# A change to a kernel

A Trainium2 kernel in raw Bass. Each change is traced through the code before it is run; then its result is given, and at the end why.

## The inputs

From the reference program:

~~~python
kernel_name = 'mk_adj_resnorm_d4_adj_r2_aa1e63'
~~~

The reference program's inputs, by name, type and shape:

~~~text
x: float32 [2048, 256]
adj: float32 [2048, 2048]
L0_gnn_W: float32 [8, 256, 32]
L0_gnn_b: float32 [8, 32]
L1_gnn_W: float32 [256, 1024]
L1_gnn_a: float32 [4, 512, 1]
L2_gnn_W1: float32 [512, 256]
L2_gnn_b1: float32 [256]
L2_gnn_W2: float32 [512, 256]
L2_gnn_b2: float32 [256]
L3_gnn_W: float32 [256, 256]
~~~

## The kernel

This version passes the check below. Parts that the changes do not touch are left out, as marked.

~~~python
import math
from contextlib import ExitStack
import concourse.bass as bass
from concourse import mybir
def graph_stack(nc, x_in, adj_in, w0_in, b0_in, w1_in, a_in, w2a_in, b1_in, w2b_in, b2_in, w3_in, out):
    F32, F16, BF16 = mybir.dt.float32, mybir.dt.float16, mybir.dt.bfloat16
    ALU, ACT, AX = mybir.AluOpType, mybir.ActivationFunctionType, mybir.AxisListType
    P = 128
    N, D = x_in.shape
    T = N // P
    H, A2 = a_in.shape[0], a_in.shape[1]
    K2 = D // P
    KI = 2 * K2 * P
    R = 4
    CH = 2 * R * P
    BANKS = CH // P
    SLOTS = 4
    GROUPS = (N // CH) * H
    STEPS = GROUPS * T
    PW = D + 2
    WS = 64.0
    LCAP = 6 * math.log(2.0)
    SLOPE = 0.01
    EPS = 1e-5
    AHEAD = 3
    FRONT = 192
    POOL_LOWS = 6
    NL = 16
    LW = N // (NL // 2)
    JH = T // 2
    FIRST_LOADS = (0, 2, 1, 3)
    FIRST_CASTS = 5
    ctx = ExitStack()
    with ctx:
        def sb(name, shape, dt):
            return ctx.enter_context(nc.sbuf_tensor(name, shape, dt))
        def sem(name):
            return ctx.enter_context(nc.semaphore(name))
# ... lines 39 to 54 left out
        mv = sb("mv", [P, R, 2], F32)
# ... lines 56 to 83 left out
        ps = ctx.enter_context(nc.psum_tensor("ps", [P, 8, 512], F32))
        s_dram = nc.dram_tensor("s_scratch", [H, N], F32, kind="Internal").ap()
        def part(base, words, dt, text, **kw):
            v = base[:, words[0]:words[1]]
            if dt is not F32:
                v = v.bitcast(dt)
            return v.rearrange(text, **kw) if text else v
        LOW = D + 8
        PSET = T * (LOW + D) // 2
# ... lines 93 to 95 left out
        STAGES = 4
        SW = JH * LW
# ... lines 98 to 102 left out
        VW = T * H * PW // 2
        val = [part(arena, (s * VW, (s + 1) * VW), F16, "p (t h f) -> p t h f", t=T, h=H) for s in range(2)]
        a_flat = ring_a[:, :, :].rearrange("p a c -> p (a c)")
        xs = part(a_flat, (0, R * D), F16, "p (s q f) -> p s q f", s=R, q=2)
# ... lines 107 to 111 left out
        SROWS = H * T
# ... lines 113 to 116 left out
        xt = ring_hl[:, :, :, :].rearrange("p a b c -> p (a b c)").rearrange("p (t c) -> p t c", t=T)
# ... lines 118 to 123 left out
        s_id0, s_id, s_one, s_nh = sem("s_id0"), sem("s_id"), sem("s_one"), sem("s_nh")
        s_wh, s_wl = sem("s_wh"), sem("s_wl")
        s_prod, s_wa, s_wah, s_was = sem("s_prod"), sem("s_wa"), sem("s_wah"), sem("s_was")
        s_xb = sem("s_xb")
        s_hi, s_lo = sem("s_hi"), sem("s_lo")
        s_t, s_xt = sem("s_t"), sem("s_xt")
        s_td = sem("s_td")
        s_tc = [sem(f"s_tc{i}") for i in range(2)]
        s_accp, s_sump, s_vp = sem("s_accp"), sem("s_sump"), sem("s_vp")
        s_w, s_ph, s_c = sem("s_w"), sem("s_ph"), sem("s_c")
        s_acc, s_sum = sem("s_acc"), sem("s_sum")
        s_deg, s_degp, s_dis, s_disw = sem("s_deg"), sem("s_degp"), sem("s_dis"), sem("s_disw")
        s_u, s_v, s_h = sem("s_u"), sem("s_v"), sem("s_h")
        s_stat, s_aggr, s_ve, s_rstd, s_norm = (sem(n) for n in ("s_stat", "s_aggr", "s_ve", "s_rstd", "s_norm"))
# ... lines 138 to 146 left out
        s_mm = sem("s_mm")
        s_z = sem("s_z")
        s_rd, s_ev, s_add = sem("s_rd"), sem("s_ev"), sem("s_add")
        s_out = sem("s_out")
        def tiles(eng, lo, hi, body):
            t = lo
            while t % R and t < hi:
                body(t, t % R)
                t += 1
            if hi - t > R:
                with eng.Fori(t // R, hi // R) as r:
                    for u in range(R):
                        body(r * R + u, u)
            else:
                for u in range(t, hi):
                    body(u, u % R)
        def groups(eng, body, after):
            body(0, 0, 0)
            with eng.Fori(0, H - 1) as c:
                body(c * 2 + 1, c, 1)
                body(c * 2 + 2, c + 1, 0)
            body(GROUPS - 1, H - 1, 1)
            after(GROUPS - 1)
        def x_loaded(t):
            return ld_x[t // R + 1 if t else 0], 16
        def cast_done(n):
            if n < FIRST_CASTS or n == FIRST_CASTS + 1:
                return s_cast, (FIRST_LOADS.index(n) if n < STAGES else min(n, FIRST_CASTS)) + 1
            return s_cast_act, max(n - FIRST_CASTS, 1)
        def cast_of(n):
            src = stage[:, n % STAGES, :].rearrange("p (j w) -> p j w", j=JH)
            return adj[:, (n % 2) * JH:(n % 2 + 1) * JH, (n // 2) * LW:(n // 2 + 1) * LW], src
        EARLY = T - R - 1
        def by_pe(k, t):
            return t if k == 0 else T + (k - 3) * (T - EARLY) + t - EARLY
        def turned(k, t):
            return s_tc[t % 2], 16 * ((k - 1) * T // 2 + t // 2 + 1)
        def prep_bank(k, u):
            return ps[:, 4 + u if k == 2 else 6 + u % 2, :]
        def by_dma(k, t):
            return 16 * ((k - 3) * EARLY + t + 1)
        at = bass.ds
        block = ctx.enter_context(nc.Block())
        @block.sync
        def _(sp):
            xr = x_in.rearrange("(t p) d -> p t d", p=P)
            sp.dma_start(x[:, 0, :], xr[:, 0, :]).then_inc(ld_x[0], 16)
# ... lines 194 to 198 left out
            def load_adj(n):
                if n >= STAGES:
                    sp.wait_ge(*cast_done(n - STAGES))
                sp.dma_start(stage[:, n % STAGES, :], adj_n[n]).then_inc(ld_adj[n % STAGES], 16)
# ... lines 203 to 216 left out
            for t in range(T):
                if t >= 2:
                    sp.wait_ge(*turned(1, t - 2))
                sp.wait_ge(s_lo, T + t + 1)
                sp.dma_start_transpose(xt[:, t, :].rearrange("p (c i) -> p c i", c=2 * K2),
                                       xg[:, t % BANKS, :, :].rearrange("p q f -> p (q f)")).then_inc(s_tc[t % 2], 16)
            sp.wait_ge(s_cap, 1)
            sp.dma_start(s_dram.rearrange("h (t p) -> (h t) p", p=P), srow).then_inc(s_srow, 16)
            sp.wait_ge(s_srow, 16)
            def load_rho(h, q):
                sp.dma_start(rho[:, q, :], s_dram[at(h, 1), q * CH:(q + 1) * CH].partition_broadcast(P))\
                  .then_inc(ld_rho[q], 16)
            load_rho(0, 0)
            load_rho(0, 1)
            with sp.Fori(1, H) as h:
                for q in range(2):
                    sp.wait_ge(s_a, h * (2 * T) + (q - 1) * T)
                    load_rho(h, q)
            for t in range(T):
                if t >= 2:
                    sp.wait_ge(*turned(2, t - 2))
                if t % R == 0:
                    if t // R < SLOTS - 1:
                        sp.wait_ge(s_mm, (GROUPS - 1) * (T - 1) + T - SLOTS + t // R + 1)
                    else:
                        sp.wait_ge(s_z, GROUPS * BANKS)
                sp.wait_ge(s_lo, 2 * T + t + 1)
                sp.dma_start_transpose(xt[:, t, :].rearrange("p (c i) -> p c i", c=2 * K2),
                                       xs[:, t % R, :, :].rearrange("p q f -> p (q f)")).then_inc(s_tc[t % 2], 16)
            for k in (3, 4):
                sp.wait_ge(s_w, k * T)
                for t in range(EARLY):
                    sp.wait_ge(s_lo, k * T + t + 1)
                    sp.dma_start_transpose(xt[:, t, :].rearrange("p (c i) -> p c i", c=2 * K2),
                                           xs[:, t % R, :, :].rearrange("p q f -> p (q f)")).then_inc(s_td, 16)
                    sp.wait_ge(s_td, by_dma(k, t))
            def store(t, u):
                sp.wait_ge(s_norm, t + (3 * T + 1))
                sp.dma_start(out.rearrange("(t p) d -> t p d", p=P)[at(t, 1)].rearrange("a p d -> p (a d)"),
                             x[:, at(t, 1), :].rearrange("p a d -> p (a d)")).then_inc(s_out, 16)
            tiles(sp, 0, T, store)
            sp.wait_ge(s_out, 16 * T)
        LAST_BANKS = [*range(R, BANKS), *range(R)]
        prep_w = {0: w0, 2: w2a, 3: w2b, 4: w3}
        def tile_of(buf, t):
            return buf[:, at(t, 1), :].rearrange("p a f -> p (a f)")
        @block.scalar
        def _(act):
            act.dma_start(w0f, w0_in.rearrange("(k p) h e -> p k (h e)", p=P)).then_inc(ld_w0, 16)
            def w0_hi():
                act.wait_ge(ld_w0, 16)
                nc.scalar.activation(w0[:, 0, :, :], w0f, ACT.Copy, scale=WS).then_inc(s_wh, 1)
            def split_hi(k, t, u, src, ready):
                ready(act)
                if k == 2 and t >= R:
                    act.wait_ge(*turned(2, t - R))
                elif k == 0 and t >= R:
                    act.wait_ge(s_t, t - R + 1)
                nc.scalar.activation(xs[:, u, 0, :], tile_of(src, t), ACT.Copy).then_inc(s_hi, 1)
            def take_t(k, t, u):
                act.wait_ge(s_t, by_pe(k, t) + 1)
                nc.scalar.activation(tile_of(xt, t), tbank[u % 2], ACT.Copy).then_inc(s_xt, 1)
            def take_p(k, t, u):
                act.wait_ge(s_w, t + (k * T + 1))
                b = prep_bank(k, u)
                dst = pset[k % 2][:, at(t, 1), 0:D].rearrange("p a f -> p (a f)")
                src = b[:, D:2 * D] if k in (2, 3) else b[:, 0:D]
                if k == 4:
                    nc.scalar.activation(tile_of(own, t), src, ACT.Copy, scale=dis2w[:, at(t, 1)])
                nc.scalar.activation(dst, src, ACT.Copy, scale=disw[:, at(t, 1)] if k == 4 else 1 / WS)\
                  .then_inc(s_ph, 1)
            def joint(k, src, ready, between={}):
                for t in range(AHEAD if k == 0 else 0):
                    split_hi(k, t, t, src, lambda e: ready(e, t))
                    if k == 0 and t == 0:
                        w0_hi()
                for t in range(1 + AHEAD - 1, T + AHEAD + 1):
                    if t < T:
                        split_hi(k, t, t % R, src, lambda e: ready(e, t))
                    if t - AHEAD < T and k == 0:
                        take_t(k, t - AHEAD, (t - AHEAD) % R)
                    if t - AHEAD > 0:
                        take_p(k, t - AHEAD - 1, (t - AHEAD - 1) % R)
                    if t - AHEAD in between:
                        between[t - AHEAD]()
            def lagged(k):
                def one(t, u):
                    take_t(k, t, u)
                    take_p(k, t, u)
                tiles(act, EARLY, T, one)
            def w1_hi(kk):
                act.wait_ge(ld_w1, 16)
                ins = nc.scalar.activation(w1[:, 0, kk, :], w1ff[:, kk, :], ACT.Copy, scale=WS)
                if kk == K2 - 1:
                    ins.then_inc(s_wh, 1)
            joint(0, x, lambda e, t: e.wait_ge(*x_loaded(t)), {11: lambda: w1_hi(0), 12: lambda: w1_hi(1)})
            act.wait_ge(s_w, T)
            for n, bi in enumerate((b1_in, b2_in)):
                act.dma_start(b12[:, n, :], bi.rearrange("(a n) -> a n", a=1).partition_broadcast(P)).then_inc(ld_b12, 16)
            def cast_n(n):
                act.wait_ge(ld_adj[n % STAGES], (n // STAGES + 1) * 16)
                nc.scalar.activation(*cast_of(n), ACT.Copy).then_inc(s_cast_act, 1)
# ... lines 319 to 324 left out
            nc.scalar.activation(w3[:, 0, :, :], w3f, ACT.Copy, scale=WS).then_inc(s_wh, 1)
            act.wait_ge(s_wa, 4 * K2)
            nc.scalar.activation(was[:, 0], wa[:, :, :, :], ACT.Copy, scale=WS).then_inc(s_wah, 1)
            for n in range(FIRST_CASTS + 2, NL):
                cast_n(n)
            def rho_exp(h, q):
                act.wait_ge(ld_rho[q], (h + 1) * 16)
                nc.scalar.activation(rho[:, q, :], rho[:, q, :], ACT.Exp, scale=-(1 - SLOPE),
                                     bias=capv[:, :]).then_inc(s_rx, 1)
            def value_hi(t, u):
                for half in range(2):
                    act.wait_ge(s_ht, t * 2 + (half + 1))
                    nc.scalar.activation(
                        val[0][:, at(t, 1), 2 * half:2 * half + 2, 0:D].rearrange("p a h f -> p (a h) f"),
                        ps[:, 2 * u + half, :].rearrange("p (h f) -> p h f", h=2), ACT.Copy, scale=1 / WS)\
                      .then_inc(s_yh, 1)
# ... lines 341 to 343 left out
            act.wait_ge(s_wl, 4)
            nc.scalar.activation(srow, ps[0:SROWS, 7, 0:P], ACT.Copy).then_inc(s_sr, 1)
            tiles(act, R - 1, T - 2 * R, value_hi)
            act.wait_ge(s_wl, 5)
# ... lines 348 to 352 left out
            def exp_adj(p, h, q, jt):
                if not (isinstance(p, int) and p == 0 and jt < SLOTS):
                    act.wait_ge(s_al, p * T + (jt + 1 - SLOTS))
                act.wait_ge(s_shift, H)
                nc.scalar.activation(ring_a[:, jt % SLOTS, :], adj[:, jt, q * CH:(q + 1) * CH], ACT.Exp,
                                     bias=shift[:, at(h, 1), jt]).then_inc(s_e, 1)
            def att_hi(p, jt):
                act.wait_ge(s_a, p * T + (jt + 1))
                if jt > 3:
                    act.wait_ge(s_mm, p * (T - 1) + (jt - 3))
                elif isinstance(p, int) and p == 0:
                    act.wait_ge(s_ht, 2 * R * (jt + 1))
                elif jt == 3:
                    act.wait_ge(s_z, p * BANKS)
                else:
                    act.wait_ge(s_mm, p * (T - 1) + (jt - 2))
                nc.scalar.activation(ring_hl[:, jt % SLOTS, 0], ring_a[:, jt % SLOTS], ACT.Copy).then_inc(s_ah, 1)
            ahead = {T - 8: [(exp_adj, (0, 0, 0, 0)), (exp_adj, (0, 0, 0, 1))], T - 6: [(att_hi, (0, 0))],
                     T - 5: [(exp_adj, (0, 0, 0, 2))], T - 4: [(att_hi, (0, 1))], T - 3: [(exp_adj, (0, 0, 0, 3))],
# ... lines 372 to 376 left out
            def scale_attention(p):
                for b in range(BANKS):
                    act.wait_ge(s_rd, p * BANKS + (b + 1))
                    nc.scalar.activation(y[:, b, :], ps[:, b, 0:D], ACT.Copy, scale=rden[:, b:b + 1]).then_inc(s_ev, 1)
            def group(p, h, q):
                first = isinstance(p, int) and p == 0
                for jt in range(T):
# ... lines 384 to 396 left out
                    if jt == T - 1 and isinstance(p, int) and p == GROUPS - 1:
                        act.wait_ge(s_al, STEPS - SLOTS + 1)
                        for t in range(AHEAD):
                            split_hi(2, t, t, x, lambda e: e.wait_ge(s_norm, t + (T + 1)))
            groups(act, group, lambda p: att_hi(p, T - 1))
            joint(2, x, lambda e, t: e.wait_ge(s_norm, t + (T + 1)))
            for k in (3, 4):
                tiles(act, 0, EARLY - EARLY % R, lambda t, u: take_p(k, t, u))
                for t in range(EARLY - EARLY % R, EARLY):
                    take_p(k, t, t % R)
                lagged(k)
        @block.tensor
        def _(pe):
            def transpose(k, t, u):
                pe.wait_ge(s_lo, t + (k * T + 1))
                if not (isinstance(t, int) and k == 0 and t < 2):
                    pe.wait_ge(s_xt, by_pe(k, t) - 1)
                for c in range(2 * K2):
                    ins = nc.tensor.transpose(tbank[u % 2][:, c * P:(c + 1) * P],
                                              xs[:, u, c // K2, (c % K2) * P:(c % K2 + 1) * P], ident[:, :])
                ins.then_inc(s_t, 1)
            TERMS = [(0, 0), (0, 1), (1, 0)]
            def project(k, t, u):
                if k == 0 and isinstance(t, int) and t == 0:
                    pe.wait_ge(s_wl, 1)
                if k in (1, 2):
                    pe.wait_ge(*turned(k, t))
                elif k > 2 and not (isinstance(t, int) and t >= EARLY):
                    pe.wait_ge(s_td, by_dma(k, t))
                else:
                    pe.wait_ge(s_xt, by_pe(k, t) + 1)
                if k == 2 and t < R:
                    pe.wait_ge(s_ev, BANKS * (GROUPS - 1) + 1 + t)
                elif k == 2:
                    pe.wait_ge(s_c, t + (k * T + 1 - R))
                elif k != 1 and not (isinstance(t, int) and k == 0 and t < 2):
                    pe.wait_ge(s_c, t + (k * T - 1))
                xtt = tile_of(xt, t)
                bank = prep_bank(k, u)
                def xpart(a, kk):
                    return xtt[:, (a * K2 + kk) * P:(a * K2 + kk + 1) * P]
                steps = [(a, b, kk) for kk in range(K2) for a, b in TERMS]
                if k == 1:
                    for n, (a, b, kk) in enumerate(steps):
                        ins = nc.tensor.matmul(sd_bank[:, t, :], xpart(a, kk),
                                               was[:, b, kk, :, :].rearrange("p s h -> p (s h)"),
                                               start=(n == 0), stop=(n == len(steps) - 1))
                    ins.then_inc(s_w, 1)
                    return
                w = prep_w[k]
                width = w.shape[3]
                for n, (a, b, kk) in enumerate(steps):
                    ins = nc.tensor.matmul(bank[:, 0:width], xpart(a, kk), w[:, b, kk, :],
                                           start=(n == 0), stop=(n == len(steps) - 1))
                ins.then_inc(s_w, 1)
            def agg_step(a, k, it, bank, j, done):
                width = D + 1 if a == 0 else D
                pp = pset[k % 2]
                lhs = adj[:, j, at(it * P, P)]
                nc.tensor.matmul(ps[:, bank, 0:width], lhs, pp[:, j, 0:width], start=(j == 0), stop=False)
                ins = nc.tensor.matmul(ps[:, bank, 0:D], lhs, pp[:, j, LOW:LOW + D], start=False, stop=(j == T - 1))
                if done:
                    ins.then_inc(s_acc, 1)
            def group0(a, k, js):
                if 0 in js and len(js) > 1:
                    order = [(j, it) for it in range(R) for j in js]
                else:
                    order = [(j, it) for j in js for it in range(R)]
                for n, (j, it) in enumerate(order):
                    if n < len(js) or it == 0:
                        pe.wait_ge(s_c, k * T + j + 1)
                    if j == 0 and a > 0:
                        pe.wait_ge(s_sum, (a - 1) * T + T - R + it + 1)
                    agg_step(a, k, it, it, j, j == T - 1)
            def joint(k, a, due, ready=lambda j: None):
                if k == 0:
                    transpose(k, 0, 0)
                j = 0
                for t in range(T):
                    if t + 1 < T and k == 0:
                        transpose(k, t + 1, (t + 1) % R)
                    project(k, t, t % R)
                    while j < due(t):
                        ready(j)
                        group0(a, k, [j])
                        j += 1
                while j < T:
                    group0(a, k, [j])
                    j += 1
            def last_tile():
                pe.wait_ge(s_sum, 4 * T - R)
                for b, lo, hi, done in ((R - 1, 0, FRONT, s_accp), (R, FRONT, D, s_acc)):
                    for j in range(T):
                        lhs = adj[:, j, (T - 1) * P:T * P]
                        for half, first in ((0, j == 0), (1, False)):
                            ins = nc.tensor.matmul(ps[:, b, lo:hi], lhs,
                                                   pset[0][:, j, LOW * half + lo:LOW * half + hi],
                                                   start=first, stop=(half == 1 and j == T - 1))
                    ins.then_inc(done, 1)
            def rest(a, knext, ready):
                k = (0, 2, 3, 4)[a]
                def one(t, u):
                    pe.wait_ge(s_sum, t + (a * T - R + 1))
                    prep = knext is not None and not (isinstance(t, int) and t == R)
                    for j in range(T):
                        if j % JH == 0:
                            ready(t, u, j // JH)
                        if j == T - 2 and prep:
                            project(knext, t - R - 1, (u - 1) % R)
                        agg_step(a, k, t, u, j, j == T - 1)
                one(R, 0)
                tiles(pe, R + 1, T if a < 3 else T - R, one)
                if a == 3:
                    for t in range(T - R, T - 1):
                        one(t, t % R)
                    last_tile()
            def tail(k, a):
                e = T - R
                plan = [([], e - 1, None), ([0, 1, 2], e, e - 1), ([3, 4], e + 1, e), ([5, 6], e + 2, e + 1),
                        ([7, 8], e + 3, e + 2), ([9, 10], None, e + 3), (list(range(11, T)), None, None)]
                for js, tt, tp in plan:
                    group0(a, k, js)
                    if tt is not None:
                        transpose(k, tt, tt % R)
                    if tp is not None:
                        project(k, tp, tp % R)
            pe.wait_ge(s_id, 1)
            def columns_cast(j):
                if j == 0:
                    pe.wait_ge(s_one, 1)
                if j % JH == 0:
                    pe.wait_ge(*cast_done(STAGES // 2 + j // JH))
            joint(0, 0, lambda t: 2 * (t + 1 - T) + T - 1, columns_cast)
            def cast_ready(t, u, half):
                if isinstance(t, int):
                    pe.wait_ge(*cast_done(t - u % 2 + half))
                else:
                    pe.wait_ge(s_cast_act, t + (half - u % 2 - FIRST_CASTS))
            rest(0, None, cast_ready)
            def values_half(t, u, half):
                xtt = tile_of(xt, t)
                if not (isinstance(t, int) and t < R):
                    pe.wait_ge(s_yl, t * 2 + (half + 1 - 2 * R))
                steps = [(a, b, kk) for kk in range(K2) for a, b in TERMS]
                for n, (a, b, kk) in enumerate(steps):
                    ins = nc.tensor.matmul(ps[:, 2 * u + half, :], xtt[:, (a * K2 + kk) * P:(a * K2 + kk + 1) * P],
                                           w1[:, b, kk, half * 512:(half + 1) * 512],
                                           start=(n == 0), stop=(n == len(steps) - 1))
                ins.then_inc(s_ht, 1)
            def values(t, u):
                for half in range(2):
                    values_half(t, u, half)
# ... lines 549 to 567 left out
            def group(p, h, q):
                first = isinstance(p, int) and p == 0
                for jt in range(T):
                    pe.wait_ge(s_al, p * T + (jt + 1))
                    for b in range(BANKS):
# ... lines 573 to 586 left out
                        if jt == T - 1:
                            ins.then_inc(s_z, 1)
                    if jt < T - 1:
                        ins.then_inc(s_mm, 1)
            group(0, 0, 0)
            with pe.Fori(0, H - 1) as c:
# ... lines 593 to 596 left out
            def attention_read(j):
                if j == 0:
                    pe.wait_ge(s_ev, BANKS * GROUPS)
            joint(2, 1, lambda t: t - 1, attention_read)
            rest(1, 3, lambda *_: None)
# ... lines 602 to 606 left out
        def _(dve):
            def cast_n(n):
                dve.wait_ge(ld_adj[n % STAGES], (n // STAGES + 1) * 16)
                nc.vector.tensor_copy(*cast_of(n)).then_inc(s_cast, 1)
            def split_lo(k, t, u, src):
                dve.wait_ge(s_hi, t + (k * T + 1))
                nc.vector.tensor_sub(xs[:, u, 1, :], tile_of(src, t), xs[:, u, 0, :]).then_inc(s_lo, 1)
            def take(k, t, u):
                b = prep_bank(k, u)
                dve.wait_ge(s_ph, t + ((k - (k > 1)) * T + 1))
                hi = pset[k % 2][:, at(t, 1), 0:D].rearrange("p a f -> p (a f)")
                lo = pset[k % 2][:, at(t, 1), LOW:LOW + D].rearrange("p a f -> p (a f)")
                ot = tile_of(own, t)
                if k in (2, 3):
                    nc.vector.scalar_tensor_tensor(ot, b[:, 0:D], 1 / WS, b12[:, k - 2, :],
                                                   op0=ALU.mult, op1=ALU.add)
                src = b[:, D:2 * D] if k in (2, 3) else b[:, 0:D]
                nc.vector.scalar_tensor_tensor(lo, src, disw[:, at(t, 1)] if k == 4 else 1 / WS, hi,
                                               op0=ALU.mult, op1=ALU.subtract).then_inc(s_c, 1)
            def hold(s, value):
                dve.wait_ge(s, value)
                nc.vector.memset(held[:, :], 0.0)
            def statistics(l, slot):
                nc.vector.bn_stats(stat[:, slot, :], x[:, l - T, :]).then_inc(s_stat, 1)
                hold(s_stat, l + 1)
                nc.vector.bn_aggr(mv[:, slot, :], stat[:, slot, :]).then_inc(s_aggr, 1)
            def normalise(l, slot, xt_, src):
                dve.wait_ge(s_rstd, l + 1)
                nc.vector.tensor_scalar(xt_, src, mv[:, slot, 0:1], rstd[:, slot:slot + 1],
                                        ALU.subtract, ALU.mult).then_inc(s_norm, 1)
            def stages(a, k, t, u):
                q, l = t + a * T, t + (a - 2) * T
                acc, xt_, ot, ht_, tot = ps[:, u, 0:D], tile_of(x, t), tile_of(own, t), tile_of(hid, t), total[:, u, :]
                def first():
                    if a == 0 and isinstance(t, int) and t == 0:
                        dve.wait_ge(s_xb, T)
                    dve.wait_ge(s_acc, q + 1)
                    if a == 0:
                        nc.vector.tensor_copy(deg[:, at(t, 1)], ps[:, u, D:D + 1]).then_inc(s_deg, 1)
                        nc.vector.tensor_tensor(tot, acc, xt_, ALU.add).then_inc(s_sum, 1)
                    elif a == 3:
                        nc.vector.scalar_tensor_tensor(ot, acc, dis[:, at(t, 1)], ot, op0=ALU.mult, op1=ALU.add)\
                          .then_inc(s_sum, 1)
                    else:
                        nc.vector.tensor_tensor(ht_ if a == 1 else ot, acc, ot, ALU.add).then_inc(s_sum, 1)
                def relu():
                    dve.wait_ge(s_sum, q + 1)
                    if a == 1:
                        nc.vector.tensor_scalar(ht_, ht_, 0.0, None, ALU.max).then_inc(s_h, 1)
                    elif a == 2:
                        nc.vector.scalar_tensor_tensor(ot, ot, 0.0, ht_, op0=ALU.max, op1=ALU.add).then_inc(s_u, 1)
                def residual():
                    if a == 2:
                        dve.wait_ge(s_u, t + 1)
                    else:
                        dve.wait_ge(s_sum, q + 1)
                    nc.vector.scalar_tensor_tensor(tot, ot, 0.0, xt_, op0=ALU.max, op1=ALU.add).then_inc(s_v, 1)
                def stats():
                    if a == 0:
                        dve.wait_ge(s_sum, q + 1)
                    else:
                        dve.wait_ge(s_v, l + 1)
                    nc.vector.bn_stats(stat[:, u, :], tot).then_inc(s_stat, 1)
                def aggregate_stats():
                    hold(s_stat, q + 1)
                    nc.vector.bn_aggr(mv[:, u, :], stat[:, u, :]).then_inc(s_aggr, 1)
# ... lines 673 to 678 left out
                    out_ += [stats, aggregate_stats]
                late_ = [lambda: normalise(q, u, xt_, tot)] if a != 1 else []
                def split():
                    if k == 1:
                        if t >= BANKS:
                            dve.wait_ge(*turned(1, t - BANKS))
                    elif k == 3 and isinstance(t, int) and t < R:
                        dve.wait_ge(*turned(2, t + T - R))
                    elif isinstance(t, int) and (t < R or t >= EARLY + R):
                        dve.wait_ge(s_t, by_pe(*((k, t - R) if t >= R else (k - 1, t + T - R))) + 1)
                    else:
                        dve.wait_ge(s_td, by_dma(k, t - R))
                    if a == 1:
                        dve.wait_ge(s_h, t + 1)
                        nc.vector.tensor_scalar(xs[:, u, 0, :], ht_, 0.0, None, ALU.max).then_inc(s_hi, 1)
                    else:
                        to = xg[:, t % BANKS, 0, :] if k == 1 else xs[:, u, 0, :]
                        nc.vector.tensor_scalar(to, tot, mv[:, u, 0:1], rstd[:, u:u + 1],
# ... lines 697 to 700 left out
            def first_sums(a, k):
# ... lines 702 to 707 left out
                    line[0]()
                rows = len(lines[0])
                for s in range(1, rows + 1):
                    for t in (1, 2):
                        if 1 <= s - (t - 1) < rows:
                            lines[t][s - (t - 1)]()
                for n, st in enumerate(lines[3][1:]):
                    if n + 1 == len(lines[3]) - len(stages(a, k, 3, 3)[1]) and k is not None:
                        take(k, 0, 0)
                    st()
            def last_sums():
                t, u = T - 1, R - 1
                for st in stages(3, None, t - 1, u - 1)[1]:
                    st()
                for n, (lo, hi) in enumerate(((0, FRONT), (FRONT, D))):
                    s_done, s_s, s_r = ((s_accp, s_sump, s_vp), (s_acc, s_sum, s_v))[n]
                    dve.wait_ge(s_done, (1, 4 * T)[n])
                    ot, tot = own[:, t, lo:hi], total[:, u, lo:hi]
                    nc.vector.scalar_tensor_tensor(ot, ps[:, u + n, lo:hi], dis[:, t:t + 1], ot,
                                                   op0=ALU.mult, op1=ALU.add).then_inc(s_s, 1)
                    dve.wait_ge(s_s, (1, 4 * T)[n])
                    nc.vector.scalar_tensor_tensor(tot, ot, 0.0, x[:, t, lo:hi], op0=ALU.max, op1=ALU.add)\
                      .then_inc(s_r, 1)
                    dve.wait_ge(s_r, (1, 2 * T)[n])
                    ins = nc.vector.bn_stats(stat_end[:, n, :], tot)
                ins.then_inc(s_stat, 1)
                hold(s_stat, 4 * T)
                nc.vector.bn_aggr(mv[:, u, :], stat_end[:, :, :]).then_inc(s_aggr, 1)
            def other_sums(a, k, fill={}):
                def one(t, u):
                    early, late_ = stages(a, k, t, u)[0], stages(a, k, t - 1, (u - 1) % R)[1]
                    if isinstance(t, int) and t == R:
                        late_ = []
                    if k is not None and k > 1 and not (isinstance(t, int) and t == R):
                        late_.append(lambda: take(k, t - R, u))
                    if isinstance(t, int) and t in fill:
                        late_.append(fill[t])
                    for n in range(max(len(early), len(late_))):
                        for st in early[n:n + 1] + late_[n:n + 1]:
                            st()
                peeled = T - R if k == 1 else 1
                for t in range(R, R + peeled):
                    one(t, t % R)
                tiles(dve, R + peeled, T if k is not None else T - R, one)
                if k is None:
                    for t in range(T - R, T - 1):
                        one(t, t % R)
                    last_sums()
                for st in stages(a, k, T - 1, R - 1)[1]:
                    st()
                if k is not None and k > 1:
                    for t in range(T - R, T):
                        take(k, t, t % R)
            def sum_products(n):
                dve.wait_ge(s_prod, n + 1)
                heads = slice(2 * (n % 2), 2 * (n % 2) + 2)
                nc.vector.reduce_sum(wa[:, n // 4, n // 2 % 2, heads], prod[:, heads], axis=AX.X).then_inc(s_wa, 1)
            CAST, SUM = cast_n, sum_products
            between = {5: [(CAST, 0)], 7: [(CAST, 2)], 9: [(CAST, 1)], 11: [(CAST, 3)], 12: [(SUM, 0)],
                       13: [(SUM, 1), (SUM, 2)], 14: [(SUM, 3), (CAST, 4), (SUM, 4)], 15: [(SUM, 5)],
                       16: [(SUM, 6)]}
            for t in range(T + AHEAD + 1):
# ... lines 770 to 778 left out
                for step, n in between.get(t - AHEAD, []):
                    step(n)
            def weight_lo(n, buf, src, halves=range(K2)):
                dve.wait_ge(s_wh, n + 1)
                for kk in halves:
                    hi, lo = buf[:, 0, kk, :], buf[:, 1, kk, :]
                    if n in (2, 3):
                        hi, lo = (v.rearrange("p (s f) -> p s f", s=2) for v in (hi, lo))
                    ins = nc.vector.scalar_tensor_tensor(lo, src[:, kk], WS, hi, op0=ALU.mult, op1=ALU.subtract)
                if kk == K2 - 1:
                    ins.then_inc(s_wl, 1)
            def was_lo():
                dve.wait_ge(s_wah, 1)
                nc.vector.scalar_tensor_tensor(was[:, 1], wa[:, :, :, :], WS, was[:, 0],
                                               op0=ALU.mult, op1=ALU.subtract).then_inc(s_was, 1)
# ... lines 794 to 809 left out
            def value_lo(t, u):
                for half in range(2):
                    dve.wait_ge(s_yh, t * 2 + (half + 1))
                    hi, lo = (val[s][:, at(t, 1), 2 * half:2 * half + 2, 0:D].rearrange("p a h f -> p (a h) f")
                              for s in range(2))
                    nc.vector.scalar_tensor_tensor(lo, ps[:, 2 * u + half, :].rearrange("p (h f) -> p h f", h=2),
                                                   1 / WS, hi, op0=ALU.mult, op1=ALU.subtract).then_inc(s_yl, 1)
            value_lo(0, 0)
            nc.vector.memset(val[0][:, :, :, D], float(H)).then_inc(s_ones, 1)
            value_lo(1, 1)
            dve.wait_ge(s_w, 2 * T)
            nc.vector.tensor_scalar(sd[:, :, :, :].rearrange("p s h t -> p t (s h)"), sd_bank, 1 / WS, None,
                                    ALU.mult).then_inc(s_c, T)
# ... lines 823 to 825 left out
            dve.wait_ge(s_dmb, 1)
            nc.vector.tensor_scalar(bias_b[:, :], dmb[:, :], -SLOPE, None, ALU.mult).then_inc(s_bias, 1)
            nc.vector.tensor_scalar(bias_g[:, :], dmb[:, :], -(1 - SLOPE), LCAP, ALU.mult, ALU.add).then_inc(s_bias, 1)
            dve.wait_ge(s_bias, 2)
# ... lines 830 to 838 left out
            dve.wait_ge(s_sr, 1)
            nc.vector.tensor_scalar(srow, srow, dcol[0:SROWS, :], 0.0, ALU.add, ALU.max).then_inc(s_cap, 1)
            value_lo(R - 1, R - 1)
            tiles(dve, R, T - 2 * R, value_lo)
            dve.wait_ge(s_gam, H)
            def weights(p, h, q, jt):
                if jt == 0:
                    dve.wait_ge(s_rx, p + 1)
                dve.wait_ge(s_e, p * T + (jt + 1))
                a = ring_a[:, jt % SLOTS, :]
                nc.vector.scalar_tensor_tensor(a, rho[:, q, :], gam[:, at(h, 1), jt], a, op0=ALU.max, op1=ALU.mult)\
                  .then_inc(s_a, 1)
            def att_lo(p, jt):
                dve.wait_ge(s_ah, p * T + (jt + 1))
                nc.vector.tensor_sub(ring_hl[:, jt % SLOTS, 1], ring_a[:, jt % SLOTS], ring_hl[:, jt % SLOTS, 0])\
                  .then_inc(s_al, 1)
# ... lines 855 to 861 left out
            def invert_sums(p, banks):
                for b in banks:
                    dve.wait_ge(s_z, p * BANKS + (b + 1))
                    nc.vector.reciprocal(rden[:, b:b + 1], ps[:, b, D:D + 1]).then_inc(s_rd, 1)
            def take_attention(p, q, banks=range(BANKS)):
                for n in range(BANKS + 1):
                    if n < BANKS:
                        b = banks[n]
                        dve.wait_ge(s_z, p * BANKS + (n + 1))
                        nc.vector.reciprocal(rden[:, b:b + 1], ps[:, b, D:D + 1]).then_inc(s_rd, 1)
                    if n == 0:
                        continue
# ... lines 874 to 878 left out
            def chunk_statistics(q, it):
                if it == 0:
                    dve.wait_ge(s_add, 32 * (GROUPS - 1))
                if it == BANKS:
                    dve.wait_ge(s_ev, BANKS * GROUPS)
                statistics(T + it, it % R)
            def chunk_normalise(it):
                normalise(T + it, it % R, x[:, it, :], x[:, it, :])
# ... lines 887 to 903 left out
            def end(p):
                att_lo(p, T - 1)
                take_attention(p, 1, LAST_BANKS)
# ... lines 907 to 945 left out
            def add_b0(t, u):
                pool.wait_ge(s_lo, t + 1)
                nc.gpsimd.tensor_tensor(tile_of(x, t), tile_of(x, t), bias0, ALU.add).then_inc(s_xb, 1)
# ... lines 949 to 957 left out
            def inv_std(l, slot):
                pool.wait_ge(s_aggr, l + 1)
                nc.gpsimd.tensor_tensor(veps[:, slot:slot + 1], mv[:, slot, 1:2], epsv[:, :], ALU.add).then_inc(s_ve, 1)
                pool.wait_ge(s_ve, l + 1)
                nc.gpsimd.tensor_tensor(rstd[:, slot:slot + 1], veps[:, slot:slot + 1], neghalf[:, 0:1], ALU.pow)\
                  .then_inc(s_rstd, 1)
            def prep_lo(k, t, u, src):
                pool.wait_ge(s_hi, t + (k * T + 1))
                to = xg[:, t % BANKS] if k == 1 else xs[:, u]
                nc.gpsimd.tensor_sub(to[:, 1, :], tile_of(src, t), to[:, 0, :]).then_inc(s_lo, 1)
# ... lines 968 to 991 left out
            def norm_and_last_lo(t, u):
                inv_std(t + 2 * T, u)
                prep_lo(4, t, u, x)
            tiles(pool, 0, T, norm_and_last_lo)
            tiles(pool, 3 * T, 4 * T, inv_std)
_ORDER = ["x", "adj", "L0_gnn_W", "L0_gnn_b", "L1_gnn_W", "L1_gnn_a", "L2_gnn_W1", "L2_gnn_b1", "L2_gnn_W2",
          "L2_gnn_b2", "L3_gnn_W"]
def kernel(**inputs):
# ... lines 1000 to 1013 left out
    for k in _ORDER:
        a = np.ascontiguousarray(host[k])
        arrays[f"in_{k}"] = a
        args.append(nc.dram_tensor(f"in_{k}", a.shape, _mybir.dt.from_np(a.dtype), kind="ExternalInput").ap())
    args.append(nc.dram_tensor("out_x", host["x"].shape, _mybir.dt.float32, kind="ExternalOutput").ap())
# ... lines 1019 to 1022 left out
~~~

## The check

Each version is built for the chip and then run in the instruction-level simulator with its race detector on. The run must end, and the outputs must be finite and agree with the reference within bounds. A version can fail by a data race, a semaphore race, a deadlock, NaN or inf, wrong values, a read of memory that it has not written, or a refusal by the build. The simulator fills memory that was never written with NaN and refuses most reads of bytes that still belong to an earlier tile. The race detector takes semaphore waits and drains, with what follows from them, as order. Queue order serves between TensorE's matmuls and transposes, except in the row-tile case below; on another engine it does not order a compute instruction's write after an earlier compute instruction's read, whatever the distance. It also counts as data races, when nothing orders them, two engines on one PSUM bank and 32-partition quadrant, reads included; two matmuls from different row tiles of one tiling mode into one bank and quadrant; and two Pool instructions in which different Q7 cores both read or both write the same 16 partitions, the cores being counted from each operand's start partition. A wait on an engine's compute instruction covers its earlier compute instructions. Most reads of SBUF or PSUM bytes last written under another tensor's name are refused, padding included.

## Change 1, to the kernel above

~~~diff
--- before.py
+++ after.py
@@ -127,7 +127,6 @@
         s_xb = sem("s_xb")
         s_hi, s_lo = sem("s_hi"), sem("s_lo")
         s_t, s_xt = sem("s_t"), sem("s_xt")
-        s_td = sem("s_td")
         s_tc = [sem(f"s_tc{i}") for i in range(2)]
         s_accp, s_sump, s_vp = sem("s_accp"), sem("s_sump"), sem("s_vp")
         s_w, s_ph, s_c = sem("s_w"), sem("s_ph"), sem("s_c")
@@ -176,15 +175,15 @@
         def cast_of(n):
             src = stage[:, n % STAGES, :].rearrange("p (j w) -> p j w", j=JH)
             return adj[:, (n % 2) * JH:(n % 2 + 1) * JH, (n // 2) * LW:(n // 2 + 1) * LW], src
-        EARLY = T - R - 1
-        def by_pe(k, t):
-            return t if k == 0 else T + (k - 3) * (T - EARLY) + t - EARLY
+        PLACES = {3: {5: [0], 6: [1, 2], 7: [3, 4], 8: [5, 6], **{t: [t - 2] for t in range(9, T)}},
+                  4: {6: [0], 7: [1], 8: [2, 3], 9: [4], 10: [5, 6], 11: [7], 12: [8], 13: [9, 10], 14: [11], 15: [12]}}
+        TAKES = {3: {5: [0], 6: [1, 2], 7: [3, 4], 8: [5, 6], **{t: [t - 2] for t in range(9, T)}},
+                 4: {4: [0, 1], 5: [2, 3], 6: [4], 8: [5, 6], 9: [7], 10: [8], 12: [9, 10], 13: [11], 14: [12]}}
+        LEFT = {3: T - 2, 4: T - 3}
         def turned(k, t):
             return s_tc[t % 2], 16 * ((k - 1) * T // 2 + t // 2 + 1)
         def prep_bank(k, u):
-            return ps[:, 4 + u if k == 2 else 6 + u % 2, :]
-        def by_dma(k, t):
-            return 16 * ((k - 3) * EARLY + t + 1)
+            return ps[:, 4 + u if k > 1 else 6 + u % 2, :]
         at = bass.ds
         block = ctx.enter_context(nc.Block())
         @block.sync
@@ -232,24 +231,20 @@
                 for q in range(2):
                     sp.wait_ge(s_a, h * (2 * T) + (q - 1) * T)
                     load_rho(h, q)
-            for t in range(T):
-                if t >= 2:
-                    sp.wait_ge(*turned(2, t - 2))
-                if t % R == 0:
-                    if t // R < SLOTS - 1:
-                        sp.wait_ge(s_mm, (GROUPS - 1) * (T - 1) + T - SLOTS + t // R + 1)
-                    else:
-                        sp.wait_ge(s_z, GROUPS * BANKS)
-                sp.wait_ge(s_lo, 2 * T + t + 1)
-                sp.dma_start_transpose(xt[:, t, :].rearrange("p (c i) -> p c i", c=2 * K2),
-                                       xs[:, t % R, :, :].rearrange("p q f -> p (q f)")).then_inc(s_tc[t % 2], 16)
-            for k in (3, 4):
-                sp.wait_ge(s_w, k * T)
-                for t in range(EARLY):
+            for k in (2, 3, 4):
+                if k > 2:
+                    sp.wait_ge(s_w, k * T)
+                for t in range(T):
+                    if t >= 2:
+                        sp.wait_ge(*turned(k, t - 2))
+                    if k == 2 and t % R == 0:
+                        if t // R < SLOTS - 1:
+                            sp.wait_ge(s_mm, (GROUPS - 1) * (T - 1) + T - SLOTS + t // R + 1)
+                        else:
+                            sp.wait_ge(s_z, GROUPS * BANKS)
                     sp.wait_ge(s_lo, k * T + t + 1)
                     sp.dma_start_transpose(xt[:, t, :].rearrange("p (c i) -> p c i", c=2 * K2),
-                                           xs[:, t % R, :, :].rearrange("p q f -> p (q f)")).then_inc(s_td, 16)
-                    sp.wait_ge(s_td, by_dma(k, t))
+                                           xs[:, t % R, :, :].rearrange("p q f -> p (q f)")).then_inc(s_tc[t % 2], 16)
             def store(t, u):
                 sp.wait_ge(s_norm, t + (3 * T + 1))
                 sp.dma_start(out.rearrange("(t p) d -> t p d", p=P)[at(t, 1)].rearrange("a p d -> p (a d)"),
@@ -274,7 +269,7 @@
                     act.wait_ge(s_t, t - R + 1)
                 nc.scalar.activation(xs[:, u, 0, :], tile_of(src, t), ACT.Copy).then_inc(s_hi, 1)
             def take_t(k, t, u):
-                act.wait_ge(s_t, by_pe(k, t) + 1)
+                act.wait_ge(s_t, t + 1)
                 nc.scalar.activation(tile_of(xt, t), tbank[u % 2], ACT.Copy).then_inc(s_xt, 1)
             def take_p(k, t, u):
                 act.wait_ge(s_w, t + (k * T + 1))
@@ -299,11 +294,6 @@
                         take_p(k, t - AHEAD - 1, (t - AHEAD - 1) % R)
                     if t - AHEAD in between:
                         between[t - AHEAD]()
-            def lagged(k):
-                def one(t, u):
-                    take_t(k, t, u)
-                    take_p(k, t, u)
-                tiles(act, EARLY, T, one)
             def w1_hi(kk):
                 act.wait_ge(ld_w1, 16)
                 ins = nc.scalar.activation(w1[:, 0, kk, :], w1ff[:, kk, :], ACT.Copy, scale=WS)
@@ -401,16 +391,13 @@
             groups(act, group, lambda p: att_hi(p, T - 1))
             joint(2, x, lambda e, t: e.wait_ge(s_norm, t + (T + 1)))
             for k in (3, 4):
-                tiles(act, 0, EARLY - EARLY % R, lambda t, u: take_p(k, t, u))
-                for t in range(EARLY - EARLY % R, EARLY):
-                    take_p(k, t, t % R)
-                lagged(k)
+                tiles(act, 0, T, lambda t, u: take_p(k, t, u))
         @block.tensor
         def _(pe):
             def transpose(k, t, u):
                 pe.wait_ge(s_lo, t + (k * T + 1))
                 if not (isinstance(t, int) and k == 0 and t < 2):
-                    pe.wait_ge(s_xt, by_pe(k, t) - 1)
+                    pe.wait_ge(s_xt, t - 1)
                 for c in range(2 * K2):
                     ins = nc.tensor.transpose(tbank[u % 2][:, c * P:(c + 1) * P],
                                               xs[:, u, c // K2, (c % K2) * P:(c % K2 + 1) * P], ident[:, :])
@@ -419,15 +406,13 @@
             def project(k, t, u):
                 if k == 0 and isinstance(t, int) and t == 0:
                     pe.wait_ge(s_wl, 1)
-                if k in (1, 2):
+                if k > 0:
                     pe.wait_ge(*turned(k, t))
-                elif k > 2 and not (isinstance(t, int) and t >= EARLY):
-                    pe.wait_ge(s_td, by_dma(k, t))
                 else:
-                    pe.wait_ge(s_xt, by_pe(k, t) + 1)
+                    pe.wait_ge(s_xt, t + 1)
                 if k == 2 and t < R:
                     pe.wait_ge(s_ev, BANKS * (GROUPS - 1) + 1 + t)
-                elif k == 2:
+                elif k > 1:
                     pe.wait_ge(s_c, t + (k * T + 1 - R))
                 elif k != 1 and not (isinstance(t, int) and k == 0 and t < 2):
                     pe.wait_ge(s_c, t + (k * T - 1))
@@ -497,29 +482,27 @@
                 k = (0, 2, 3, 4)[a]
                 def one(t, u):
                     pe.wait_ge(s_sum, t + (a * T - R + 1))
-                    prep = knext is not None and not (isinstance(t, int) and t == R)
                     for j in range(T):
                         if j % JH == 0:
                             ready(t, u, j // JH)
-                        if j == T - 2 and prep:
-                            project(knext, t - R - 1, (u - 1) % R)
+                        for n in PLACES[knext].get(t, []) if knext in PLACES and j == T - 2 else []:
+                            project(knext, n, n % R)
                         agg_step(a, k, t, u, j, j == T - 1)
                 one(R, 0)
-                tiles(pe, R + 1, T if a < 3 else T - R, one)
+                if knext in PLACES:
+                    for t in range(R + 1, T):
+                        one(t, t % R)
+                else:
+                    tiles(pe, R + 1, T if a < 3 else T - R, one)
                 if a == 3:
                     for t in range(T - R, T - 1):
                         one(t, t % R)
                     last_tile()
             def tail(k, a):
-                e = T - R
-                plan = [([], e - 1, None), ([0, 1, 2], e, e - 1), ([3, 4], e + 1, e), ([5, 6], e + 2, e + 1),
-                        ([7, 8], e + 3, e + 2), ([9, 10], None, e + 3), (list(range(11, T)), None, None)]
-                for js, tt, tp in plan:
-                    group0(a, k, js)
-                    if tt is not None:
-                        transpose(k, tt, tt % R)
-                    if tp is not None:
-                        project(k, tp, tp % R)
+                group0(a, k, range(0, 5))
+                for n, t in enumerate(range(LEFT[k], T)):
+                    project(k, t, t % R)
+                    group0(a, k, range(5 + 4 * n, 9 + 4 * n if t < T - 1 else T))
             pe.wait_ge(s_id, 1)
             def columns_cast(j):
                 if j == 0:
@@ -682,12 +665,10 @@
                     if k == 1:
                         if t >= BANKS:
                             dve.wait_ge(*turned(1, t - BANKS))
-                    elif k == 3 and isinstance(t, int) and t < R:
-                        dve.wait_ge(*turned(2, t + T - R))
-                    elif isinstance(t, int) and (t < R or t >= EARLY + R):
-                        dve.wait_ge(s_t, by_pe(*((k, t - R) if t >= R else (k - 1, t + T - R))) + 1)
+                    elif t < R:
+                        dve.wait_ge(*turned(k - 1, t + T - R))
                     else:
-                        dve.wait_ge(s_td, by_dma(k, t - R))
+                        dve.wait_ge(*turned(k, t - R))
                     if a == 1:
                         dve.wait_ge(s_h, t + 1)
                         nc.vector.tensor_scalar(xs[:, u, 0, :], ht_, 0.0, None, ALU.max).then_inc(s_hi, 1)
@@ -711,9 +692,7 @@
                     for t in (1, 2):
                         if 1 <= s - (t - 1) < rows:
                             lines[t][s - (t - 1)]()
-                for n, st in enumerate(lines[3][1:]):
-                    if n + 1 == len(lines[3]) - len(stages(a, k, 3, 3)[1]) and k is not None:
-                        take(k, 0, 0)
+                for st in lines[3][1:]:
                     st()
             def last_sums():
                 t, u = T - 1, R - 1
@@ -738,26 +717,36 @@
                     early, late_ = stages(a, k, t, u)[0], stages(a, k, t - 1, (u - 1) % R)[1]
                     if isinstance(t, int) and t == R:
                         late_ = []
-                    if k is not None and k > 1 and not (isinstance(t, int) and t == R):
-                        late_.append(lambda: take(k, t - R, u))
                     if isinstance(t, int) and t in fill:
                         late_.append(fill[t])
                     for n in range(max(len(early), len(late_))):
                         for st in early[n:n + 1] + late_[n:n + 1]:
                             st()
-                peeled = T - R if k == 1 else 1
+                def whole(t):
+                    early, late_ = stages(a, k, t, t % R)
+                    for st in early + (stages(a, k, t - 1, (t - 1) % R)[1][:-1] if t > R else []):
+                        st()
+                    if a == 1:
+                        late_[-1]()
+                    for n in TAKES[k].get(t, []):
+                        take(k, n, n % R)
+                    if a == 2:
+                        late_[-1]()
+                peeled = T - R if k is not None else 1
                 for t in range(R, R + peeled):
-                    one(t, t % R)
+                    if k in TAKES:
+                        whole(t)
+                    else:
+                        one(t, t % R)
                 tiles(dve, R + peeled, T if k is not None else T - R, one)
                 if k is None:
                     for t in range(T - R, T - 1):
                         one(t, t % R)
                     last_sums()
-                for st in stages(a, k, T - 1, R - 1)[1]:
+                for st in stages(a, k, T - 1, R - 1)[1][:-1 if k in TAKES else None]:
                     st()
-                if k is not None and k > 1:
-                    for t in range(T - R, T):
-                        take(k, t, t % R)
+                for t in range(LEFT[k], T) if k in TAKES else []:
+                    take(k, t, t % R)
             def sum_products(n):
                 dve.wait_ge(s_prod, n + 1)
                 heads = slice(2 * (n % 2), 2 * (n % 2) + 2)
~~~

### Trace

1. Hunks in order.
 - `s_td` goes.
 - `EARLY`, `by_pe`, `by_dma` go. `PLACES`, `TAKES`, `LEFT` come, and `prep_bank` gives banks 4..7 for every k > 1.
 - Sync: one transpose loop for k = 2, 3, 4 over all T tiles, on `s_tc[t % 2]`.
 - Scalar: `take_t` waits `s_t, t + 1`; `lagged` goes; `take_p` runs through `tiles(act, 0, T, ...)`.
 - Tensor: `transpose` now serves k = 0 only; `project` waits `turned` for k > 0 and `s_c` with lag R for k > 1; `rest` follows `PLACES`; `tail` is rewritten.
 - Vector: `split` waits `turned`; `first_sums` loses its take; `whole` replaces `one` for k in `TAKES`; the closing late stages and takes are cut differently.

2. Sizes. The `between` table and `range(11, T)` in the old tail fit T = 16; `b[:, D:2 * D]` in a 512-word bank fits D = 256. So R = 4 and BANKS = 8; the k = 3 layer comes from a = 1 and the k = 4 layer from a = 2.

3. Do stale names remain? `by_pe`, `by_dma`, `EARLY`, `s_td` and `lagged` lose every printed use. Lines 602 to 606 and 887 to 903 are left out; nothing is claimed of them.

4. Transpose counts. `turned(k, t)` is 16 * ((k-1)*8 + t//2 + 1). For k = 2, t = 0 it is 144, after eight k = 1 transposes of that parity. For k = 3, t = 14 it is 16 * 24 = 384, and k = 4 starts at 400. Can two DMAs share one semaphore in flight? `sp.wait_ge(*turned(k, t - 2))` prevents it inside a layer. Across layers, for k = 3 and 4, `sp.wait_ge(s_w, k * T)` covers every earlier projection, and each of those with k > 0 waited on its own `turned`. The same wait protects `xt` from being overwritten early. The Trainium skill's DMA page asks for one semaphore per in-flight slot and the full 16 count; both hold. Both transposes come from the one SP stream, so the cross-stream corruption named there does not arise.

5. Banks. `project(3, 0)` writes bank 4 and waits `s_c >= 45`, which is `take(2, 12)` at 32 + 13, the last reader of bank 4. At t = 4 it waits 49, which is `take(3, 0)`. `project(4, 0)` waits 61, `take(3, 12)`. The vector take waits `s_ph`, so the scalar read is covered too. Aggregation stays in banks 0..3. `last_tile` uses bank 4 after `s_sum >= 60`, which follows the last k = 4 take in vector order. No conflict.

6. Could a=1 lock up? `whole(5)` takes 0, projected in tensor tile 5 before its j = 14 step, hence before the `s_acc` on which `whole(5)` waits. `project(3, 5)` and `(3, 6)` at tile 8 need takes 1 and 2, done in `whole(6)`; `split(3, 6)` also ran there, through `if a == 1: late_[-1]()`. At t = 15 tile 13 is projected; its split is in `whole(13)` and its bank was freed by take 9 in `whole(11)`. `LEFT[3]` = 14 leaves 14 and 15 for the tail. No cycle.

7. Could a=2 lock up? `TAKES[4][4]` is [0, 1], yet `PLACES[4]` projects 0 at tile 6 and 1 at tile 7. So the vector engine in `whole(4)` waits for tensor tiles 6 and 7. These need `s_sum` of tiles 2 and 3, which `first_sums` supplies. `whole(5)` wants 2, 3 from tile 8, whose sum wait is tile 4, already issued. `whole(8)` wants 5, 6 from tile 10, needing sum 6. `whole(14)` wants 12 from tile 15, needing sum 11 and take 8, done in `whole(10)`. The lead is always within the four banks. No deadlock.

8. Order of the late stages. `late_` begins as `[normalise]` for a != 1, and `split` joins it in left-out lines. Which comes first? The printed `split` reads `mv` and `rstd` of the tile with no wait on `s_rstd`; only `normalise` has `dve.wait_ge(s_rstd, l + 1)`. Also, pool's `prep_lo(4, t, u, x)` reads `tile_of(x, t)` after waiting only `s_hi, t + 65`, and `normalise` is what writes that x. The passing kernel therefore needs `normalise` ahead of `split`, so `late_` should be [normalise, split].

9. With that list, what does `whole(4)` do for a = 2? `early, late_ = stages(a, k, t, t % R)` takes the lists of tile 4 itself. The early part ends in `aggregate_stats`, which issues `bn_aggr(mv[:, 0, :])`. At t = R nothing of tile 3 is added. Then come takes 0 and 1, then `late_[-1]()`, which is `split` of tile 4. `normalise` of tile 4 comes only in `whole(5)`, from `stages(a, k, t - 1, ...)[1][:-1]`. So `split(4)` reads `mv[:, 0]` just written on the same queue, with no wait on `s_aggr`, and `rstd[:, 0]`, which pool writes after `s_aggr >= 37`, with no wait on `s_rstd >= 37`. The takes wait `s_ph` for tiles 0 and 1, whose chain reaches back to the earlier splits, not to pool's work on tile 4. The Trainium skill's VectorE page says its pipeline drain does not make a same-engine read after write safe, so the `mv` read is open too.

10. The same reorder opens x. `split(4)` raises `s_hi` to 69, so pool's `prep_lo(4, 4)` may read x tile 4, while `normalise` writes that tile later in `whole(5)`. Nothing orders the two. It recurs at t = 5..15; at the end `[:-1 if k in TAKES else None]` runs only `normalise` of tile 15, after its split.

11. Does the opposite list rescue it? With [split, normalise], `whole` would run `normalise(t)` and then `split(t)` one tile later. But `first_sums` shows late stages executed in list order, partly left out, and there `split` would read `rstd` unwaited, as it would in `one`. That list contradicts the passing version. For a = 1 the list is [split] alone and `s_h` covers it, so that layer is sound.

12. Weighing. Counts, banks and progress close. The a = 2 pass has reads of `mv`, `rstd` and x that no printed wait orders, on every schedule. Stale statistics would give wrong values as well, but the detector meets the unordered accesses first. The forecast is a data race; the remaining doubt is the unseen line that adds `split` to `late_`.

Verdict before the run: it fails with a data race (chance of passing: 13 in 100).

### Result

The version failed with a data race.

~~~text
RaceCondition: Single-core race (core 0)
READ(mv) without proper synchronization with prior op WRITE(mv) which is DVE instruction #764, but this READ is only synchronized with DVE instructions through #762.
Prior Instruction I-8121 : DVE BNStatsAggregate out=[dt.float32@mv_set:[[8, 128], [1, 2]]] in=[dt.float32@stat_set:[[24, 128], [1, 6]]]  update:S[s_aggr]++1
Current Instruction I-8127 : DVE TensorScalarPtr wait:S[s_tc0]>=400 out=[dt.float16@ring_a_set:[[8192, 128], [1, 256]]] in=[dt.float32@total_set:[[1024, 128], [1, 256]], dt.float32@mv_set:[[8, 128], [1, 1]], dt.float32@rstd_set:[[4, 128], [1, 1]]] op0=AluOpType.subtract reverse0=False op1=AluOpType.mult reverse1=False apply_transpose=False is_tensor_scalar_addr=False is_scalar_tensor_tensor=False is_tensor_tensor_scan=False negate_second_output=False  update:S[s_hi]++1
~~~

## Trying a fix

Steps 8 to 10 of the trace found this. The message's write is tile 4's `bn_aggr`; its read waits `s_tc0>=400`, which is `turned(4, 0)`, so it is `split` of tile 4. For a = 2 a repair can put `normalise` of the same tile first, including tile 15.

~~~diff
--- before.py
+++ after.py
@@ -731,6 +731,6 @@
                     for n in TAKES[k].get(t, []):
                         take(k, n, n % R)
-                    if a == 2:
-                        late_[-1]()
+                    if a == 2 and t > R:
+                        stages(a, k, t - 1, (t - 1) % R)[1][-1]()
                 peeled = T - R if k is not None else 1
                 for t in range(R, R + peeled):
@@ -744,5 +744,5 @@
                         one(t, t % R)
                     last_sums()
-                for st in stages(a, k, T - 1, R - 1)[1][:-1 if k in TAKES else None]:
+                for st in stages(a, k, T - 1, R - 1)[1][:-1 if k == 3 else None]:
                     st()
                 for t in range(LEFT[k], T) if k in TAKES else []:
~~~

`normalise` waits `s_rstd` for its tile, covering both statistics, and then precedes `split`, so `s_hi` also covers x. The new risk is a lock-up from the later split. `whole(6)` takes 4 after `whole(5)` split it, and `whole(14)` takes 12 after `whole(13)`; pool needs only `split(t - 2)` to supply `normalise(t - 1)`. Tile 15 is split before the closing takes. Progress closes; a fault hidden in the last layer or in left-out lines remains possible. Chance of passing: 87 in 100.

The patched version passed the check.

The pass confirms that `split` placed behind `normalise` of the same tile clears the race, and that the tables `PLACES` and `TAKES` still make progress; the patched version was not run on a chip. The patch cures the fault. It gives up the place of `split` in its own tile's call for a = 2: each `split` from tile 4 to tile 14 moves to the next call of `whole`, and that of tile 15 moves to the closing stages, still before the closing takes. The two hunks were not tested apart. For a = 1 nothing needs mending, since `s_h` covers `split` there.

## Why change 1 failed

The deciding rule is that vector queue order is not completion; the check's terms and the Trainium skill's VectorE page give it. Before the change, `one` ran the whole late list of the previous tile, so the wait on `s_rstd` in `normalise` stood ahead of `split`, and it follows Pool's wait on `s_aggr`.

That page says one intervening instruction removed its measured staleness, and two takes intervene here, so the `mv` read alone may be harmless. The same reorder leaves `rstd`, written by Pool, without a wait and lets `prep_lo` read x before `normalise` writes it: harm on a chip is likely (not run).

The trace in hindsight. Step 9 decided it, and the message bears it out. Step 8 inferred the order [normalise, split] from printed reads, since the line that adds `split` is left out; the reported order of instructions settles it for this pass. The x race of step 10 is not named by the message (not run); the patched version lacks it, because `normalise` now precedes the `s_hi` increment. The reported read stands after the a = 1 pass in vector order, so nothing here speaks against step 6. The failing run did not settle the progress argument of step 7; the patched version ran to the end with the same `PLACES` and `TAKES`, though with `split` one call later for a = 2.

To carry over. When a change splits a list of stages between calls, check which stage holds the wait that the others rely on: here `split` had no `s_rstd` wait of its own and was safe only behind `normalise` of the same tile.
